# A change to a kernel

A Trainium2 kernel in raw Bass for eight cores. Each change is traced through the code before it is run; then its result is given, and at the end why.

## The inputs

From the reference program:

~~~python
kernel_name = 'mk_sandwich_d1_jaxref_1024_32bc75'
def setup_inputs(seed: int = 0):
    np.random.seed(seed)
    _w = jnp.asarray
    def _L0_attn_setup():
        import jax, jax.numpy as jnp
        import numpy as np
        D_MODEL = 1024
        NUM_HEADS = 16
        D_K = D_MODEL // NUM_HEADS
        key = jax.random.key(seed)
        k1, k2, k3, k4, k5 = jax.random.split(key, 5)
        scale = 1.0 / np.sqrt(D_MODEL)
        x = jax.random.normal(k1, (2, 8192, D_MODEL), dtype=jnp.float32)
        W_qkv = jax.random.normal(k2, (D_MODEL, 3 * D_MODEL), dtype=jnp.float32) * scale
        b_qkv = jax.random.normal(k3, (3 * D_MODEL,), dtype=jnp.float32) * 0.01
        W_out = jax.random.normal(k4, (D_MODEL, D_MODEL), dtype=jnp.float32) * scale
        b_out = jax.random.normal(k5, (D_MODEL,), dtype=jnp.float32) * 0.01
        return {'x': x, 'W_qkv': W_qkv, 'b_qkv': b_qkv, 'W_out': W_out, 'b_out': b_out}
    _L0_attn_in = _L0_attn_setup()
    def _L0_ffn_setup():
        import jax, jax.numpy as jnp
        import numpy as np
        NUM_EXPERTS = 8
        HIDDEN = 1024
        FFN = 4096
        BATCH = 2
        SEQ = 2048
        key = jax.random.key(seed)
        k_x, k_g, k_u, k_d = jax.random.split(key, 4)
        scale_in = 1.0 / np.sqrt(HIDDEN)
        scale_mid = 1.0 / np.sqrt(FFN)
        return {'hidden_states': jax.random.normal(k_x, (BATCH, SEQ, HIDDEN), dtype=jnp.float32), 'Wg': jax.random.normal(k_g, (NUM_EXPERTS, HIDDEN, FFN), dtype=jnp.float32) * scale_in, 'Wu': jax.random.normal(k_u, (NUM_EXPERTS, HIDDEN, FFN), dtype=jnp.float32) * scale_in, 'Wd': jax.random.normal(k_d, (NUM_EXPERTS, FFN, HIDDEN), dtype=jnp.float32) * scale_mid}
    _L0_ffn_in = _L0_ffn_setup()
    _d = {
        "L0_attn_x": _L0_attn_in["x"],
        "L0_attn_W_qkv": _L0_attn_in["W_qkv"],
        "L0_attn_b_qkv": _L0_attn_in["b_qkv"],
        "L0_attn_W_out": _L0_attn_in["W_out"],
        "L0_attn_b_out": _L0_attn_in["b_out"],
        "L0_ffn_Wg": _L0_ffn_in["Wg"],
        "L0_ffn_Wu": _L0_ffn_in["Wu"],
        "L0_ffn_Wd": _L0_ffn_in["Wd"],
    }
    _x0 = _d["L0_attn_x"]
    _d["L0_attn_x"] = jax.random.normal(jax.random.fold_in(jax.random.key(seed), 1), (1, 16384, 1024), dtype=_x0.dtype)
    del _x0
    return _d
~~~

## The kernel

This version passes the check below. Lines that stand in the diff are not repeated here, as marked.

~~~python
import numpy as np
from contextlib import ExitStack
import concourse.bass as bass
import concourse.mybir as mybir
from concourse.bass_utils import run_bass_kernel_spmd
F32 = mybir.dt.float32
BF16 = mybir.dt.bfloat16
AF = mybir.ActivationFunctionType
ALU = mybir.AluOpType
AX = mybir.AxisListType
NCORE = 8
T = 2048
NT = 16
D = 1024
NE = 8
FF = 4096
G = 512
NG = FF // G
NJ = T // 512
NGP = NE * NG
NQ = NGP * NJ
EPS = 1e-5
NU = T // 32
LAST = 76
# ... lines 25 to 35 stand in the diff
def l1_tile(i, after):
    g, r = divmod(i - after - 1, 4)
    return g + 8 if r == 0 and 0 <= g < 8 else None
def transposed_order():
    for g in range(4):
        yield ("l1", g)
    for g in range(4, 8):
        yield ("l1", g)
    for i in range(LAST):
        if i < NU:
            yield ("v", i)
        if 0 <= i - 2 < NU:
            yield ("p", i - 2)
        if l1_tile(i, 2) is not None:
            yield ("l1", l1_tile(i, 2))
        if tile_at(i, 15) is not None:
            yield ("l2", tile_at(i, 15))
RING = {key: n for n, key in enumerate(transposed_order())}
def block(q):
    if q < NQ - 1:
        return q // NJ, (q % NJ) * 512, 512
    return NGP - 1, T - 512 + 256 * (q - (NQ - 1)), 256
def d_pieces(q):
# ... lines 59 to 65 stand in the diff
    D_PREV[_n] = _at.get(d_slot(_n))
    _at[d_slot(_n)] = _n
def build():
    nc = bass.Bass("TRN2", target_bir_lowering=False)
    x_d = nc.dram_tensor("x", [T, D], F32, kind="ExternalInput").ap()
    wqkv_d = nc.dram_tensor("wqkv", [6, 128, 8, 512], F32, kind="ExternalInput").ap()
    bqkv_d = nc.dram_tensor("bqkv", [128, 24], F32, kind="ExternalInput").ap()
    wout_d = nc.dram_tensor("wout", [D, D], F32, kind="ExternalInput").ap()
    bout_d = nc.dram_tensor("bout", [D], F32, kind="ExternalInput").ap()
    wg_d = nc.dram_tensor("wg", [NE, D, FF], F32, kind="ExternalInput").ap()
    wu_d = nc.dram_tensor("wu", [NE, D, FF], F32, kind="ExternalInput").ap()
    wd_d = nc.dram_tensor("wd", [NE, FF, D], F32, kind="ExternalInput").ap()
    out_d = nc.dram_tensor("out", [T, D], F32, kind="ExternalOutput").ap()
    xsp_d = nc.dram_tensor("xspill", [T, D], F32, kind="Internal").ap()
    ctx = ExitStack()
    top = 16512
    def at(name, shape, dt, offset):
        return nc.alloc_sbuf_tensor_at(name, shape, dt, offset=offset)
    def new(name, shape, dt, nbytes):
        nonlocal top
        t = at(name, shape, dt, top)
        top += (nbytes + 31) // 32 * 32
        return t
    def sem(name):
        return ctx.enter_context(nc.semaphore(name))
    ident = new("ident", [128, 128], BF16, 256)
    mask8 = new("mask8", [128, 8], BF16, 16)
    maskb = new("maskb", [128, 512], BF16, 1024)
    ones1 = new("ones1", [1, 128], BF16, 256)
    bo_sb = new("bo_sb", [1, D], BF16, 2048)
    bq_sb = new("bq_sb", [128, 24], F32, 96)
    bqs = new("bqs", [128, 8], F32, 32)
    mhalf = new("mhalf", [128, 1], F32, 4)
    st6 = new("st6", [128, 3, 2, 12], F32, 288)
    mv = new("mv", [128, 3, 2, 2], F32, 48)
    rstd = new("rstd", [128, 3, 2], F32, 24)
    shift = new("shift", [128, NT], F32, 64)
    mvf = new("mvf", [128, NT, 2], F32, 128)
    rstdf = new("rstdf", [128, NT], F32, 64)
    bfin = new("bfin", [128, NT], F32, 64)
    nmx = new("nmx", [128, 3, 4], F32, 48)
    ssum = new("ssum", [128, 3, 4], F32, 48)
    rs = new("rs", [128, 3, 4], F32, 48)
    probs = new("probs", [128, 3, 512], BF16, 3072)
    pT = new("pT", [128, 2, 4, 128], BF16, 2048)
    v2 = new("v2", [128, 4, 4, 64], BF16, 2048)
    ln2tok = new("ln2tok", [128, D], BF16, 2048)
# ... lines 113 to 119 stand in the diff
    o = top
    ln1 = new("ln1", [128, 2, D], BF16, 4096)
    silb = at("silb", [128, 2, 512], BF16, o)
    o = top
    wout_sb = new("wout_sb", [128, 8, D], BF16, 16384)
    rel = at("rel", [128, 4, D], F32, o)
    o = top
    wqkv_sb = new("wqkv_sb", [128, 6, 8, 512], BF16, 49152)
    wg_b = at("wg_b", [128, 2, 8, G], BF16, o)
    wu_b = at("wu_b", [128, 2, 8, G], BF16, o + 16384)
    wd_b = at("wd_b", [128, 2, 4, D], BF16, o + 32768)
    o = top
    qT = new("qT", [128, 64, 128], BF16, 16384)
    kT = new("kT", [128, 64, 128], BF16, 16384)
# ... lines 134 to 139 stand in the diff
    ps_s = p_ctx.enter_context(nc.psum_tensor("ps_s", [128, 2, 4, 128], F32))
    ps_c = p_ctx.enter_context(nc.psum_tensor("ps_c", [128, 8, 64], F32))
    ps_o = p_ctx.enter_context(nc.psum_tensor("ps_o", [128, 512], F32))
    p_ctx.close()
    ps_d0 = ctx.enter_context(nc.psum_tensor("ps_d0", [128, 2, 512], F32))
# ... lines 145 to 154 stand in the diff
    s_wq = [sem(f"s_wq{n}") for n in range(6)]
# ... lines 156 to 162 stand in the diff
    s_vc = sem("s_vc")
    s_v = sem("s_v")
    s_g1 = sem("s_g1")
    s_stat = sem("s_stat")
    s_rstd = sem("s_rstd")
    s_l1n = sem("s_l1n")
    s_x1 = sem("s_x1")
    s_l2n = sem("s_l2n")
    s_trp = sem("s_trp")
    s_tre = sem("s_tre")
    s_qmm = sem("s_qmm")
    s_qev = sem("s_qev")
    s_omm = sem("s_omm")
    s_yev = sem("s_yev")
    s_sc = sem("s_sc")
    s_max = sem("s_max")
    s_exp = sem("s_exp")
    s_rec = sem("s_rec")
    s_prob = sem("s_prob")
    s_cmm = sem("s_cmm")
    s_cev = sem("s_cev")
# ... lines 184 to 189 stand in the diff
    s_bf = sem("s_bf")
# ... lines 191 to 206 stand in the diff
            y.dma_start(xsp_t[:, g], xr[:, g % 2]).then_inc(s_spill[g % 2], 16)
            if g + 2 < NT:
# ... lines 209 to 215 stand in the diff
        spill(1)
        load_in(15)
        for g in range(2, NT):
            spill(g)
        y.wait_ge(s_l2n, NT)
        y.wait_ge(s_omm, 2 * NT)
        y.wait_ge(s_spill[0], 16 * 8)
        y.wait_ge(s_spill[1], 16 * 8)
        for t in range(6):
            y.dma_start(rel_rows(t), xsp_t[:, t]).then_inc(s_rel[t % 6], 16)
        for t in range(14):
            y.wait_ge(s_fin, t + 1)
            if t + 6 < NT:
                y.dma_start(rel_rows(t + 6), xsp_t[:, t + 6]).then_inc(s_rel[t % 6], 16)
            y.dma_start(out_t[:, t], acc[:, t]).then_inc(s_out, 16)
        for t in range(14, NT):
            y.wait_ge(s_finv, t - 13)
# ... lines 233 to 253 stand in the diff
            nonlocal n_ln, n_g
            n_ln += 1
            n_g += 1
            g.wait_ge(s_stat, n_ln)
            g.tensor_scalar(dst, var, EPS, None, ALU.add).then_inc(s_g1, 1)
            g.wait_ge(s_g1, n_g)
# ... lines 260 to 278 stand in the diff
                g.wait_ge(s_rec, u + 1)
                pv = probs[:, u % 3].rearrange("p (g k) -> p g k", g=4)
                g.tensor_tensor(pv, pv, rs[:, u % 3].unsqueeze(2).broadcast_to([128, 4, 128]),
                                ALU.mult).then_inc(s_prob, 1)
            if tile_at(i, 13) is not None:
                std_of(2, tile_at(i, 13))
            if tile_at(i, 12) is not None:
# ... lines 286 to 298 stand in the diff
            g.wait_ge(s_rstd, n_ln)
            g.tensor_tensor(bfin[:, t:t + 1], mvf[:, t, 0:1], rstdf[:, t:t + 1], ALU.mult).then_inc(s_g1, 1)
            n_g += 1
            g.wait_ge(s_g1, n_g)
            g.tensor_tensor(bfin[:, t:t + 1], shift[:, t:t + 1], bfin[:, t:t + 1],
                            ALU.subtract).then_inc(s_bf, 1)
        def last_add(t):
            g.wait_ge(s_aff, t + 1)
            g.wait_ge(s_rel[t % 6], 16 * (t // 6 + 1))
            g.tensor_tensor(acc[:, t], acc[:, t], rel_rows(t), ALU.add).then_inc(s_fin, 1)
        for c in range(3):
            for t in range(4 * c, 4 * c + 4):
                last_bias(t)
            for t in range(4 * c, 4 * c + 4):
                last_add(t)
        last_bias(12)
        last_bias(13)
        last_add(12)
        last_bias(14)
        last_add(13)
        last_bias(15)
    def tensor(pe):
        def transpose8(key, src):
            b = RING[key]
            if b >= 2:
                pe.wait_ge(s_tre, b - 1)
            for k in range(8):
                tr = pe.transpose(ps_r[:, b % 2, k], src[:, k * 128:(k + 1) * 128], ident[:])
            tr.then_inc(s_trp, 1)
        def ln1_t(g):
            pe.wait_ge(s_l1n, g + 1)
            transpose8(("l1", g), ln1[:, g % 2])
# ... lines 331 to 338 stand in the diff
                pe.wait_ge(s_wq[k // 4], 16)
            if n >= 2:
                pe.wait_ge(s_qev, n - 1)
            for kd in range(8):
                mm = pe.matmul(ps_q[:, n % 2], wqkv_sb[:, k // 4, kd, (k % 4) * 128:(k % 4 + 1) * 128],
                               ln1T[:, c % 2, kd], start=(kd == 0), stop=(kd == 7))
            mm.then_inc(s_qmm, 1)
        def score(u):
# ... lines 347 to 353 stand in the diff
            for j in range(4):
                mm = pe.matmul(ps_s[:, u % 2, j], qT[half, 4 * w + j], kT[half, 4 * w + j],
                               start=False, stop=(j == 3))
            mm.then_inc(s_sc, 1)
        def v_t(u):
            c, w = divmod(u, 16)
            half = slice(64 * (c % 2), 64 * (c % 2) + 64)
            b = RING[("v", u)]
            pe.wait_ge(s_tre, b - 1)
            for j in range(4):
                tr = pe.transpose(ps_r[:, b % 2, j, 0:64], vT[half, 4 * w + j],
                                  ident[half, 64 * (c % 2):64 * (c % 2) + 64])
            tr.then_inc(s_trp, 1)
        def p_t(u):
            b = RING[("p", u)]
            pe.wait_ge(s_tre, b - 1)
            pe.wait_ge(s_prob, u + 1)
            for j in range(4):
                tr = pe.transpose(ps_r[:, b % 2, j], probs[:, u % 3, j * 128:(j + 1) * 128], ident[:])
            tr.then_inc(s_trp, 1)
        def context(u):
            pe.wait_ge(s_tre, RING[("p", u)] + 1)
            if u % 2 == 0 and u >= 2:
                pe.wait_ge(s_cev, u // 2)
            for j in range(4):
                for par in range(2):
                    mm = pe.matmul(ps_c[64 * par:64 * par + 64, 4 * (u % 2) + j], v2[:, u % 4, j],
                                   pT[:, u % 2, j, 64 * par:64 * par + 64], start=True, stop=True)
            mm.then_inc(s_cmm, 1)
        def out_proj(g, half):
            if half == 0:
                pe.wait_ge(s_cev, 2 * g + 2)
                if g == 0:
                    pe.wait_ge(s_wo, 16)
                    pe.wait_ge(s_bo, 16)
            if 2 * g + half >= 1:
                pe.wait_ge(s_yev, 2 * g + half)
            pe.matmul(ps_o[:], ones1[:], bo_sb[:, half * 512:(half + 1) * 512], start=True, stop=False)
            for k in range(8):
# ... lines 393 to 398 stand in the diff
            par = gp % 2
# ... lines 400 to 452 stand in the diff
                context(i - 3)
            if tile_at(i, 9) is not None:
                out_proj(tile_at(i, 9), 0)
            if tile_at(i, 11) is not None:
# ... lines 457 to 476 stand in the diff
            a.wait_ge(s_qmm, n + 1)
            if k == 0 and c >= 2:
                a.wait_ge(s_trp, RING[("v", 16 * (c - 1) - 1)] + 1)
            for par in range(2):
                src = ps_q[64 * par:64 * par + 64, n % 2].rearrange("p (g t) -> p g t", t=8)
                h = 8 * par + pair
                bias = bqs if kind == 0 else bq_sb
                ev = a.activation(dst[base:base + 64, :, h * 8:h * 8 + 8], src, AF.Identity,
                                  bias=bias[64 * par:64 * par + 64, k:k + 1], scale=0.125 if kind == 0 else 1.0)
            ev.then_inc(s_qev, 1)
        def exps(u):
            a.wait_ge(s_max, u + 1)
            if u >= 3:
                a.wait_ge(s_trp, RING[("p", u - 3)] + 1)
            for j in range(4):
                ex = a.activation(probs[:, u % 3, j * 128:(j + 1) * 128], ps_s[:, u % 2, j], AF.Exp,
                                  bias=nmx[:, u % 3, j:j + 1], scale=1.0, accum_out=ssum[:, u % 3, j:j + 1])
            ex.then_inc(s_exp, 1)
        def y_out(g, half):
            a.wait_ge(s_omm, 2 * g + half + 1)
            if g >= 1 and half == 0:
                a.wait_ge(s_x1, g)
            a.activation(ybuf[:, half * 512:(half + 1) * 512], ps_o[:], AF.Identity).then_inc(s_yev, 1)
        def silu(c):
            a.wait_ge(s_gmm, c + 1)
            if c >= 2:
# ... lines 503 to 527 stand in the diff
                    affine(4 * (q - (NQ - 2)) + kh)
        for t in range(12, NT):
            affine(t)
    def vector(v):
        n_v = 0
        n_ln = 0
        def step(ins):
            nonlocal n_v
            n_v += 1
            ins.then_inc(s_v, 1)
        def statistics(kind, t, src, dst=None):
            v.bn_stats(st6[:, kind, t % 2, 0:6], src[:, 0:512])
            step(v.bn_stats(st6[:, kind, t % 2, 6:12], src[:, 512:1024]))
            v.wait_ge(s_v, n_v)
            v.bn_aggr(mv[:, kind, t % 2] if dst is None else dst, st6[:, kind, t % 2]).then_inc(s_stat, 1)
        def rstd_wait():
            nonlocal n_ln
# ... lines 545 to 556 stand in the diff
            if g >= 2:
                v.wait_ge(s_trp, RING[("l1", g - 2)] + 1)
            v.tensor_scalar(ln1[:, g % 2], rows(g), mv[:, 0, g % 2, 0:1], rstd[:, 0, g % 2:g % 2 + 1],
                            ALU.subtract, ALU.mult).then_inc(s_l1n, 1)
        def l1_evac(g):
# ... lines 562 to 568 stand in the diff
            v.wait_ge(s_yev, 2 * g + 2)
            statistics(1, g, ybuf)
        def residual(g):
            rstd_wait()
            v.wait_ge(s_xr[g % 2], 16 * (g // 2 + 1))
            v.scalar_tensor_tensor(xr[:, g % 2], ybuf[:], rstd[:, 1, g % 2:g % 2 + 1], xr[:, g % 2],
                                   ALU.mult, ALU.add).then_inc(s_x1, 1)
            v.tensor_scalar(shift[:, g:g + 1], mv[:, 1, g % 2, 0:1], rstd[:, 1, g % 2:g % 2 + 1], -1.0,
                            ALU.mult, ALU.mult)
            v.wait_ge(s_x1, g + 1)
            statistics(2, g, xr[:, g % 2])
        def l2_norm(g):
            rstd_wait()
            if g >= 1:
                v.wait_ge(s_trp, RING[("l2", g - 1)] + 1)
            v.tensor_scalar(ln2tok[:], xr[:, g % 2], mv[:, 2, g % 2, 0:1], rstd[:, 2, g % 2:g % 2 + 1],
                            ALU.subtract, ALU.mult).then_inc(s_l2n, 1)
        def l2_evac(g):
            v.wait_ge(s_trp, RING[("l2", g)] + 1)
            v.tensor_copy(ln2T[:, :, g * 128:(g + 1) * 128], ps_r[:, RING[("l2", g)] % 2]).then_inc(s_tre, 1)
        def row_max(u):
            v.wait_ge(s_sc, u + 1)
            v.tensor_reduce(nmx[:, u % 3], ps_s[:, u % 2], AX.X, ALU.max, negate=True).then_inc(s_max, 1)
        def recip(u):
            v.wait_ge(s_exp, u + 1)
            v.reciprocal(rs[:, u % 3], ssum[:, u % 3]).then_inc(s_rec, 1)
        def v_evac(u):
            v.wait_ge(s_trp, RING[("v", u)] + 1)
            if u >= 4:
                v.wait_ge(s_cmm, u - 3)
            v.tensor_copy(v2[:, u % 4], ps_r[:, RING[("v", u)] % 2, 0:4, 0:64]).then_inc(s_tre, 1)
        def p_evac(u):
            v.wait_ge(s_trp, RING[("p", u)] + 1)
            if u >= 2:
                v.wait_ge(s_cmm, u - 1)
            v.tensor_copy(pT[:, u % 2], ps_r[:, RING[("p", u)] % 2, 0:4]).then_inc(s_tre, 1)
        def c_evac(m):
            g, half = divmod(m, 2)
            v.wait_ge(s_cmm, 2 * m + 2)
            if g >= 3:
                v.wait_ge(s_omm, 2 * (g - 2))
            v.tensor_copy(ctxT[:, g % 3, :, half * 64:(half + 1) * 64].rearrange("p k (j t) -> p j k t", t=8),
# ... lines 611 to 623 stand in the diff
            dst = acc[:, 4 * jj + m // 2, (m % 2) * 512:(m % 2 + 1) * 512]
            v.wait_ge(s_dmm, n + 1)
            if gp == 0:
                v.tensor_copy(dst, ps_d[d_slot(n)]).then_inc(s_acc, 1)
            else:
                v.tensor_add(dst, ps_d[d_slot(n)], dst).then_inc(s_acc, 1)
        def last_stats(t):
            v.wait_ge(s_acc, 8 * (NQ - 4) + 2 * t + 2)
            statistics(0, t, acc[:, t], mvf[:, t])
        def last_add(t):
            v.wait_ge(s_aff, t + 1)
# ... lines 635 to 658 stand in the diff
                p_evac(i - 2)
            if l1_tile(i, 2) is not None:
                l1_evac(l1_tile(i, 2))
            if tile_at(i, 15) is not None:
                l2_evac(tile_at(i, 15))
            if tile_at(i, 14) is not None:
                l2_norm(tile_at(i, 14))
            if l1_tile(i, 1) is not None:
                l1_norm(l1_tile(i, 1))
            if tile_at(i, 13) is not None:
                residual(tile_at(i, 13))
            if tile_at(i, 12) is not None:
# ... lines 671 to 682 stand in the diff
            for n in d_pieces(q - 1):
                accumulate(n)
                if n >= 8 * (NQ - 4) and n % 2 == 1:
                    last_stats((n - 8 * (NQ - 4)) // 2)
        for t in range(14, NT):
            last_add(t)
    with nc.Block() as blk:
        blk.gpsimd(gpsimd)
        blk.vector(vector)
        blk.tensor(tensor)
        blk.scalar(scalar)
        blk.sync(sync)
    ctx.close()
    return nc
_cache = {}
def kernel(L0_attn_x, L0_attn_W_qkv, L0_attn_b_qkv, L0_attn_W_out, L0_attn_b_out,
           L0_ffn_Wg, L0_ffn_Wu, L0_ffn_Wd):
    if 'nc' not in _cache:
        _cache['nc'] = build()
    nc = _cache['nc']
    x = np.ascontiguousarray(np.asarray(L0_attn_x, dtype=np.float32).reshape(NCORE * T, D))
    wqkv = np.asarray(L0_attn_W_qkv, dtype=np.float32).reshape(D, 16, 3, 64).transpose(0, 2, 1, 3)
    wqkv = np.ascontiguousarray(wqkv.reshape(8, 128, 6, 512).transpose(2, 1, 0, 3))
    bqkv = np.asarray(L0_attn_b_qkv, dtype=np.float32).reshape(16, 3, 64).transpose(1, 0, 2)
    bqkv = np.ascontiguousarray(bqkv.reshape(24, 128).T)
    wout = np.ascontiguousarray(np.asarray(L0_attn_W_out, dtype=np.float32))
    bout = np.ascontiguousarray(np.asarray(L0_attn_b_out, dtype=np.float32))
    wg = np.ascontiguousarray(np.asarray(L0_ffn_Wg, dtype=np.float32))
    wu = np.ascontiguousarray(np.asarray(L0_ffn_Wu, dtype=np.float32))
    wd = np.ascontiguousarray(np.asarray(L0_ffn_Wd, dtype=np.float32))
    in_maps = []
    for c in range(NCORE):
        in_maps.append({
            "x": np.ascontiguousarray(x[c * T:(c + 1) * T]),
            "wqkv": wqkv, "bqkv": bqkv, "wout": wout, "bout": bout,
            "wg": wg, "wu": wu, "wd": wd,
        })
    res = run_bass_kernel_spmd(nc, in_maps, core_ids=list(range(NCORE)))
    out = np.concatenate([r["out"] for r in res.results], axis=0)
    return out.reshape(1, NCORE * T, D)
~~~

## The check

Each version is built for the chip and then run in the instruction-level simulator with its race detector on. The run must end, and the outputs must be finite and agree with the reference within bounds. A version can fail by a data race, a semaphore race, a deadlock, NaN or inf, wrong values, a read of memory that it has not written, or a refusal by the build. The simulator fills memory that was never written with NaN and refuses most reads of bytes that still belong to an earlier tile. The race detector takes semaphore waits and drains, with what follows from them, as order. Queue order serves between TensorE's matmuls and transposes, except in the row-tile case below; on another engine it does not order a compute instruction's write after an earlier compute instruction's read, whatever the distance. It also counts as data races, when nothing orders them, two engines on one PSUM bank and 32-partition quadrant, reads included; two matmuls from different row tiles of one tiling mode into one bank and quadrant; and two Pool instructions in which different Q7 cores both read or both write the same 16 partitions, the cores being counted from each operand's start partition. A wait on an engine's compute instruction covers its earlier compute instructions. Most reads of SBUF or PSUM bytes last written under another tensor's name are refused, padding included.

## Change 1, to the kernel above

~~~diff
--- before.py
+++ after.py
@@ -25,11 +25,18 @@
 NEG = -1e30
 def l1_at(g):
     return 1 + 4 * (g - 8)
+QKV_START = ([(0, k) for k in range(8)] + [(1, k) for k in range(4)] + [(0, k) for k in range(8, 12)]
+             + [(1, k) for k in range(4, 8)] + [(0, k) for k in range(12, 24)])
 def qkv_pieces(i):
     c, u = divmod(i, 16)
+    if c == 0:
+        return [(1, 8 + u)]
     if c >= NJ - 1:
         return []
-    return [24 * (c + 1) + n for n in range(24 * u // 16, 24 * (u + 1) // 16)]
+    return [(c + 1, n) for n in range(24 * u // 16, 24 * (u + 1) // 16)]
+QKV_ORDER = QKV_START + [p for i in range(NU) for p in qkv_pieces(i)]
+QKV_AT = {p: n for n, p in enumerate(QKV_ORDER)}
+QKV_DONE = [1 + max(QKV_AT[c, k] for k in range(24)) for c in range(NJ)]
 def tile_at(i, first):
     g, r = divmod(i - first, 4)
     return g if r == 0 and 0 <= g < NT else None
@@ -59,7 +66,9 @@
     n = 8 * q if q < NQ else 8 * q - 4
     return range(n, n + (8 if q < NQ - 1 else 4))
 def d_slot(n):
-    return 2 + n % 2 if n < 8 else n % 4
+    return 4 + n % 4 if n < 16 else n % 4
+def early(i):
+    return divmod(i - 48, 2) if 48 <= i < 64 else None
 D_PREV = {}
 _at = {}
 for _n in range(8 * NQ):
@@ -113,7 +122,9 @@
     ybuf = new("ybuf", [128, D], F32, 4096)
     ctxT = new("ctxT", [128, 3, 8, 128], BF16, 6144)
     xr = new("xr", [128, 2, D], F32, 8192)
+    o = top
     ln2T = new("ln2T", [128, 8, T], BF16, 32768)
+    xst = at("xst", [128, 4, D], F32, o)
     o = top
     xin = new("xin", [128, 2, D], F32, 8192)
     hbuf = at("hbuf", [128, 2, 4, 512], BF16, o)
@@ -134,6 +145,9 @@
     vT = new("vT", [128, 64, 128], BF16, 16384)
     ln1T = new("ln1T", [128, 2, 8, 512], BF16, 16384)
     acc = at("acc", [128, NT, D], F32, o)
+    tbuf = at("tbuf", [128, 512], F32, o + 49152)
+    abuf = at("abuf", [128, 512], F32, o + 51200)
+    hbx = at("hbx", [128, 4, 512], BF16, o + 53248)
     p_ctx = ExitStack()
     ps_r = p_ctx.enter_context(nc.psum_tensor("ps_r", [128, 2, 8, 128], BF16))
     ps_q = p_ctx.enter_context(nc.psum_tensor("ps_q", [128, 2, 512], F32))
@@ -145,10 +159,11 @@
     ps_g = ctx.enter_context(nc.psum_tensor("ps_g", [128, 2, 512], F32))
     ps_u = ctx.enter_context(nc.psum_tensor("ps_u", [128, 2, 512], F32))
     ps_d1 = ctx.enter_context(nc.psum_tensor("ps_d1", [128, 2, 512], F32))
-    ps_d = [ps_d0[:, 0], ps_d0[:, 1], ps_d1[:, 0], ps_d1[:, 1]]
+    ps_d = [ps_d0[:, 0], ps_d0[:, 1], ps_d1[:, 0], ps_d1[:, 1], ps_g[:, 0], ps_g[:, 1], ps_u[:, 0], ps_u[:, 1]]
     x_t = x_d.rearrange("(t p) d -> p t d", p=128)
     xsp_t = xsp_d.rearrange("(t p) d -> p t d", p=128)
     out_t = out_d.rearrange("(t p) d -> p t d", p=128)
+    s_xst = [sem(f"s_xst{n}") for n in range(4)]
     s_xin = [sem("s_xin0"), sem("s_xin1")]
     s_xr = [sem("s_xr0"), sem("s_xr1")]
     s_spill = [sem("s_spill0"), sem("s_spill1")]
@@ -156,7 +171,9 @@
     s_bq = sem("s_bq")
     s_wo = sem("s_wo")
     s_bo = sem("s_bo")
-    s_wf = [sem("s_wf0"), sem("s_wf1")]
+    s_wg = [sem("s_wg0"), sem("s_wg1")]
+    s_wu = [sem("s_wu0"), sem("s_wu1")]
+    s_wd = [sem("s_wd0"), sem("s_wd1")]
     s_rel = [sem(f"s_rel{n}") for n in range(6)]
     s_out = sem("s_out")
     s_gc = sem("s_gc")
@@ -184,6 +201,7 @@
     s_gmm = sem("s_gmm")
     s_umm = sem("s_umm")
     s_sil = sem("s_sil")
+    s_a = sem("s_a")
     s_h = sem("s_h")
     s_dmm = sem("s_dmm")
     s_acc = sem("s_acc")
@@ -191,16 +209,18 @@
     s_aff = sem("s_aff")
     s_fin = sem("s_fin")
     s_finv = sem("s_finv")
+    def hid(q):
+        return hbx if q == 2 else hbuf[:, q % 2]
     def rel_rows(t):
         return xr[:, t % 6] if t % 6 < 2 else rel[:, t % 6 - 2]
     def sync(y):
         y.dma_start(xr[:, 0], x_t[:, 0]).then_inc(s_xr[0], 16)
-        y.dma_start(xr[:, 1], x_t[:, 1]).then_inc(s_xr[1], 16)
         y.dma_start(xin[:, 0], x_t[:, 2]).then_inc(s_xin[0], 16)
-        y.dma_start(xin[:, 1], x_t[:, 3]).then_inc(s_xin[1], 16)
-        y.dma_start(bq_sb[:], bqkv_d).then_inc(s_bq, 16)
+        y.wait_ge(s_wq[0], 16)
+        y.dma_start(xst[:, 0], x_t[:, 4]).then_inc(s_xst[0], 16)
+        y.dma_start(xst[:, 2], x_t[:, 6]).then_inc(s_xst[2], 16)
         def load_in(g):
-            y.wait_ge(s_l1n, g - 1)
+            y.wait_ge(s_l1n, g - 1 if g >= 10 else g - 5)
             y.dma_start(xin[:, g % 2], x_t[:, g]).then_inc(s_xin[g % 2], 16)
         def spill(g):
             y.wait_ge(s_x1, g + 1)
@@ -209,7 +229,8 @@
                 y.wait_ge(s_l2n, g + 1)
                 y.wait_ge(s_spill[g % 2], 16 * (g // 2 + 1))
                 y.dma_start(xr[:, g % 2], x_t[:, g + 2]).then_inc(s_xr[g % 2], 16)
-        for g in range(4, 14):
+        y.wait_ge(s_wq[5], 16)
+        for g in range(8, 14):
             load_in(g)
         spill(0)
         load_in(14)
@@ -233,21 +254,14 @@
             y.dma_start(out_t[:, t], acc[:, t]).then_inc(s_out, 16)
         y.wait_ge(s_out, 16 * NT)
     def gpsimd(g):
-        for n in range(6):
-            g.dma_start(wqkv_sb[:, n], wqkv_d[n]).then_inc(s_wq[n], 16)
-            if n == 0:
-                g.memset(ident[:], 0.0).then_inc(s_gc, 1)
-                g.memset(mask8[:], NEG).then_inc(s_gc, 1)
-                g.memset(mhalf[:], -0.5)
-                g.wait_ge(s_gc, 2)
-                g.affine_select(out=ident[:], in_=ident[:], compare_op=ALU.not_equal, fill=1.0, base=0,
-                                pattern=[[-1, 128]], channel_multiplier=1).then_inc(s_gc, 1)
-                for m in range(16):
-                    g.wait_ge(s_gc, 3 + m)
-                    g.affine_select(out=mask8[:], in_=mask8[:], compare_op=ALU.not_equal, fill=0.0, base=-8 * m,
-                                    pattern=[[-1, 8]], channel_multiplier=1).then_inc(s_gc, 1)
-        g.dma_start(bo_sb[:], bout_d[None, :]).then_inc(s_bo, 16)
-        g.dma_start(wout_sb[:], wout_d.rearrange("(k p) e -> p k e", p=128)).then_inc(s_wo, 16)
+        g.memset(ident[:], 0.0).then_inc(s_gc, 1)
+        g.memset(mask8[:], NEG).then_inc(s_gc, 1)
+        g.memset(mhalf[:], -0.5)
+        g.wait_ge(s_gc, 2)
+        g.affine_select(out=ident[:], in_=ident[:], compare_op=ALU.not_equal, fill=1.0, base=0,
+                        pattern=[[-1, 128]], channel_multiplier=1).then_inc(s_gc, 1)
+        g.wait_ge(s_xin[0], 16)
+        g.dma_start(wqkv_sb[:, 0], wqkv_d[0]).then_inc(s_wq[0], 16)
         n_ln = 0
         n_g = 0
         def std(dst, var):
@@ -260,19 +274,32 @@
             g.tensor_tensor(dst, dst, mhalf[:], ALU.pow).then_inc(s_rstd, 1)
         def std_of(kind, t):
             std(rstd[:, kind, t % 2:t % 2 + 1], mv[:, kind, t % 2, 1:2])
-        def weights(gp):
-            par = gp % 2
+        def load_g(gp):
             e, gi = divmod(gp, NG)
-            if gp >= 2:
-                g.wait_ge(s_dmm, 32 * (gp - 1))
-            g.dma_start(wg_b[:, par], wg_d[e].rearrange("(k p) f -> p k f", p=128)[
-                :, :, gi * G:(gi + 1) * G]).then_inc(s_wf[par], 16)
-            g.dma_start(wu_b[:, par], wu_d[e].rearrange("(k p) f -> p k f", p=128)[
-                :, :, gi * G:(gi + 1) * G]).then_inc(s_wf[par], 16)
-            g.dma_start(wd_b[:, par], wd_d[e].rearrange("(k p) f -> p k f", p=128)[
-                :, gi * 4:(gi + 1) * 4, :]).then_inc(s_wf[par], 16)
-        for t in range(8):
+            g.dma_start(wg_b[:, gp % 2], wg_d[e].rearrange("(k p) f -> p k f", p=128)[
+                :, :, gi * G:(gi + 1) * G]).then_inc(s_wg[gp % 2], 16)
+        def load_u(gp):
+            e, gi = divmod(gp, NG)
+            g.dma_start(wu_b[:, gp % 2], wu_d[e].rearrange("(k p) f -> p k f", p=128)[
+                :, :, gi * G:(gi + 1) * G]).then_inc(s_wu[gp % 2], 16)
+        def load_d(gp):
+            e, gi = divmod(gp, NG)
+            g.dma_start(wd_b[:, gp % 2], wd_d[e].rearrange("(k p) f -> p k f", p=128)[
+                :, gi * 4:(gi + 1) * 4, :]).then_inc(s_wd[gp % 2], 16)
+        def columns_read(n):
+            g.wait_ge(s_qmm, QKV_AT[3, 4 * n + 3] + 1)
+        for t in range(4):
             std_of(0, t)
+        for n in range(1, 6):
+            g.dma_start(wqkv_sb[:, n], wqkv_d[n]).then_inc(s_wq[n], 16)
+        for m in range(16):
+            g.wait_ge(s_gc, 3 + m)
+            g.affine_select(out=mask8[:], in_=mask8[:], compare_op=ALU.not_equal, fill=0.0, base=-8 * m,
+                            pattern=[[-1, 8]], channel_multiplier=1).then_inc(s_gc, 1)
+        for t in range(4, 8):
+            std_of(0, t)
+        g.dma_start(bo_sb[:], bout_d[None, :]).then_inc(s_bo, 16)
+        g.dma_start(wout_sb[:], wout_d.rearrange("(k p) e -> p k e", p=128)).then_inc(s_wo, 16)
         for i in range(LAST):
             if 0 <= i - 1 < NU:
                 u = i - 1
@@ -286,13 +313,20 @@
                 std_of(1, tile_at(i, 12))
             if l1_tile(i, 0) is not None:
                 std_of(0, l1_tile(i, 0))
-            if i == 48:
-                g.wait_ge(s_qmm, 96)
-                weights(0)
-            if i == 52:
-                weights(1)
+            if i in (36, 39):
+                columns_read((i - 36) // 3)
+                load_g((i - 36) // 3)
+            if i in (42, 45):
+                columns_read(2 + (i - 42) // 3)
+                load_u((i - 42) // 3)
+            if i in (47, 50):
+                columns_read(4 + (i - 47) // 3)
+                load_d((i - 47) // 3)
         for gp in range(2, NGP):
-            weights(gp)
+            g.wait_ge(s_dmm, 32 * (gp - 1))
+            load_g(gp)
+            load_u(gp)
+            load_d(gp)
         def last_bias(t):
             nonlocal n_g
             std(rstdf[:, t:t + 1], mvf[:, t, 1:2])
@@ -331,8 +365,8 @@
         def ln2_t(g):
             pe.wait_ge(s_l2n, g + 1)
             transpose8(("l2", g), ln2tok[:])
-        def project(n):
-            c, k = divmod(n, 24)
+        def project(c, k):
+            n = QKV_AT[c, k]
             if k == 0:
                 pe.wait_ge(s_tre, RING[("l1", 4 * c + 3)] + 1)
             if c == 0 and k % 4 == 0:
@@ -347,7 +381,9 @@
             c, w = divmod(u, 16)
             half = slice(64 * (c % 2), 64 * (c % 2) + 64)
             if w == 0:
-                pe.wait_ge(s_qev, 24 * (c + 1))
+                pe.wait_ge(s_qev, QKV_DONE[c])
+                if c == 0:
+                    pe.wait_ge(s_vc, 2)
             if u >= 2:
                 pe.wait_ge(s_exp, u - 1)
             pe.matmul(ps_s[:, u % 2].rearrange("p a b -> p (a b)"), ident[:], maskb[:], start=True, stop=False)
@@ -393,6 +429,22 @@
                 mm = pe.matmul(ps_o[:], ctxT[:, g % 3, k], wout_sb[:, k, half * 512:(half + 1) * 512],
                                start=False, stop=(k == 7))
             mm.then_inc(s_omm, 1)
+        def half_piece(c, up):
+            q, kh = divmod(c, 4)
+            if kh == 0 and not up:
+                pe.wait_ge(s_tre, RING[("l2", 4 * q + 3)] + 1)
+            if c == 0:
+                pe.wait_ge(s_qev, 96)
+                pe.wait_ge((s_wu if up else s_wg)[0], 16)
+            elif up:
+                pe.wait_ge(s_h, c)
+            else:
+                pe.wait_ge(s_a, c)
+            w = wu_b if up else wg_b
+            for kd in range(8):
+                mm = pe.matmul(ps_g[:, up], w[:, 0, kd, kh * 128:(kh + 1) * 128],
+                               ln2T[:, kd, q * 512:(q + 1) * 512], start=(kd == 0), stop=(kd == 7))
+            mm.then_inc(s_umm if up else s_gmm, 1)
         def gate_up(q, kh):
             gp, t0, nt = block(q)
             jj = t0 // 512
@@ -400,53 +452,65 @@
             toks = slice(t0, t0 + nt)
             c = 4 * q + kh
             if kh == 0 and jj == 0:
-                pe.wait_ge(s_wf[par], 48 * (gp // 2 + 1))
+                pe.wait_ge(s_wg[par], 16 * (gp // 2 + 1))
             if kh == 0 and gp == 0:
                 pe.wait_ge(s_tre, RING[("l2", 4 * jj + 3)] + 1)
-            if c == 0:
-                pe.wait_ge(s_qev, 96)
+            if c == 8:
+                pe.wait_ge(s_a, 8)
                 pe.wait_ge(s_exp, NU)
-            if c >= 2:
-                pe.wait_ge(s_sil, c - 1)
-                pe.wait_ge(s_h, c - 1)
+            if c in (12, 13):
+                pe.wait_ge(s_acc, 16)
+            pe.wait_ge(s_sil, c - 1)
+            pe.wait_ge(s_h, c - 1)
             for kd in range(8):
                 mm = pe.matmul(ps_g[:, c % 2, 0:nt], wg_b[:, par, kd, kh * 128:(kh + 1) * 128], ln2T[:, kd, toks],
                                start=(kd == 0), stop=(kd == 7))
             mm.then_inc(s_gmm, 1)
+            if kh == 0 and jj == 0:
+                pe.wait_ge(s_wu[par], 16 * (gp // 2 + 1))
             for kd in range(8):
                 mm = pe.matmul(ps_u[:, c % 2, 0:nt], wu_b[:, par, kd, kh * 128:(kh + 1) * 128], ln2T[:, kd, toks],
                                start=(kd == 0), stop=(kd == 7))
             mm.then_inc(s_umm, 1)
-        def down(q):
+        def down_piece(q, m):
+            n = d_pieces(q)[m]
             par = block(q)[0] % 2
-            pe.wait_ge(s_h, 4 * (q + 1))
-            if q == 0:
+            if m == 0:
+                pe.wait_ge(s_h, 4 * (q + 1))
+                if q % 4 == 0:
+                    pe.wait_ge(s_wd[par], 16 * (q // 8 + 1))
+            if n == 0:
+                pe.wait_ge(s_h, 12)
+            if n == 16:
+                pe.wait_ge(s_tre, len(RING))
                 pe.wait_ge(s_cev, NU // 2)
                 pe.wait_ge(s_yev, 2 * NT)
-            if q == 1:
-                pe.wait_ge(s_tre, len(RING))
-            for m, n in enumerate(d_pieces(q)):
-                if D_PREV[n] is not None:
-                    pe.wait_ge(s_acc, D_PREV[n] + 1)
-                for kh in range(4):
-                    mm = pe.matmul(ps_d[d_slot(n)], hbuf[:, q % 2, kh, (m // 2) * 128:(m // 2 + 1) * 128],
-                                   wd_b[:, par, kh, (m % 2) * 512:(m % 2 + 1) * 512],
-                                   start=(kh == 0), stop=(kh == 3))
-                mm.then_inc(s_dmm, 1)
-        pe.wait_ge(s_gc, 19)
-        pe.wait_ge(s_vc, 1)
+            if D_PREV[n] is not None:
+                pe.wait_ge(s_acc, D_PREV[n] + 1)
+            for kh in range(4):
+                mm = pe.matmul(ps_d[d_slot(n)], hid(q)[:, kh, (m // 2) * 128:(m // 2 + 1) * 128],
+                               wd_b[:, par, kh, (m % 2) * 512:(m % 2 + 1) * 512],
+                               start=(kh == 0), stop=(kh == 3))
+            mm.then_inc(s_dmm, 1)
+        def down(q):
+            for m in range(len(d_pieces(q))):
+                down_piece(q, m)
+        pe.wait_ge(s_gc, 3)
         for g in range(4):
             ln1_t(g)
-        for n in range(24):
-            project(n)
-            if n in (6, 10, 14, 18):
-                ln1_t(4 + (n - 6) // 4)
+        for c, k in QKV_START:
+            if (c, k) == (1, 0):
+                for g in range(4, 8):
+                    ln1_t(g)
+            project(c, k)
         for i in range(LAST):
             if i < NU:
                 score(i)
                 v_t(i)
-            for n in qkv_pieces(i):
-                project(n)
+            for c, k in qkv_pieces(i):
+                project(c, k)
+            if early(i) is not None:
+                half_piece(*early(i))
             if 0 <= i - 2 < NU:
                 p_t(i - 2)
             if 0 <= i - 3 < NU:
@@ -457,20 +521,22 @@
                 out_proj(tile_at(i, 11), 1)
             if l1_tile(i, 2) is not None:
                 ln1_t(l1_tile(i, 2))
-            if i == 72:
-                down(0)
             if tile_at(i, 15) is not None:
                 ln2_t(tile_at(i, 15))
-            if 64 <= i < 72:
-                gate_up((i - 64) // 4, i % 4)
-        for q in range(2, NQ + 1):
+            if 64 <= i < 68:
+                gate_up(2, i - 64)
+            if 68 <= i < 76:
+                n = 2 * (i - 68)
+                down_piece(n // 8, n % 8)
+                down_piece(n // 8, n % 8 + 1)
+        for q in range(3, NQ + 1):
             for kh in range(4):
                 gate_up(q, kh)
             down(q - 1)
         down(NQ)
     def scalar(a):
-        def evacuate(n):
-            c, k = divmod(n, 24)
+        def evacuate(c, k):
+            n = QKV_AT[c, k]
             kind, pair = divmod(k, 8)
             base = 64 * (c % 2)
             dst = (qT, kT, vT)[kind]
@@ -503,25 +569,46 @@
                 a.wait_ge(s_h, c - 1)
             nt = block(c // 4)[2]
             a.activation(silb[:, c % 2, 0:nt], ps_g[:, c % 2, 0:nt], AF.Silu).then_inc(s_sil, 1)
+        def tanh(c):
+            a.wait_ge(s_gmm, c + 1)
+            if c >= 1:
+                a.wait_ge(s_a, c)
+            a.activation(tbuf[:], ps_g[:, 0], AF.Tanh, scale=0.5).then_inc(s_sil, 1)
+        def c_evac(m):
+            g, half = divmod(m, 2)
+            a.wait_ge(s_cmm, 2 * m + 2)
+            a.wait_ge(s_omm, 2 * (g - 2))
+            a.activation(ctxT[:, g % 3, :, half * 64:(half + 1) * 64].rearrange("p k (j t) -> p j k t", t=8),
+                         ps_c[:].rearrange("p j (k t) -> p j k t", t=8), AF.Identity).then_inc(s_cev, 1)
         def affine(t):
             a.wait_ge(s_bf, t + 1)
             a.activation(acc[:, t], acc[:, t], AF.Identity, bias=bfin[:, t:t + 1],
                          scale=rstdf[:, t:t + 1]).then_inc(s_aff, 1)
+        a.dma_start(xr[:, 1], x_t[:, 1]).then_inc(s_xr[1], 16)
+        a.dma_start(xin[:, 1], x_t[:, 3]).then_inc(s_xin[1], 16)
+        a.dma_start(bq_sb[:], bqkv_d).then_inc(s_bq, 16)
+        a.wait_ge(s_wq[0], 16)
+        a.dma_start(xst[:, 1], x_t[:, 5]).then_inc(s_xst[1], 16)
+        a.dma_start(xst[:, 3], x_t[:, 7]).then_inc(s_xst[3], 16)
         a.wait_ge(s_vc, 1)
-        for n in range(24):
-            evacuate(n)
+        for c, k in QKV_START:
+            evacuate(c, k)
         for i in range(LAST):
             if i < NU:
                 exps(i)
-            for n in qkv_pieces(i):
-                evacuate(n)
+            for c, k in qkv_pieces(i):
+                evacuate(c, k)
             if tile_at(i, 9) is not None:
                 y_out(tile_at(i, 9), 0)
             if tile_at(i, 11) is not None:
                 y_out(tile_at(i, 11), 1)
-            if 64 <= i < 72:
-                silu(i - 64)
-        for q in range(2, NQ + 1):
+            if i % 2 == 1 and 24 <= (i - 5) // 2 < NU // 2:
+                c_evac((i - 5) // 2)
+            if early(i) is not None and not early(i)[1]:
+                tanh(early(i)[0])
+            if 64 <= i < 68:
+                silu(i - 56)
+        for q in range(3, NQ + 1):
             for kh in range(4):
                 silu(4 * q + kh)
                 if q >= NQ - 2:
@@ -545,12 +632,14 @@
             n_ln += 1
             v.wait_ge(s_rstd, n_ln)
         def rows(g):
-            return xr[:, g] if g < 2 else xin[:, g % 2]
+            return xr[:, g] if g < 2 else xst[:, g - 4] if 4 <= g < 8 else xin[:, g % 2]
         def l1_stats(g):
             if g < 2:
                 v.wait_ge(s_xr[g], 16)
+            elif 4 <= g < 8:
+                v.wait_ge(s_xst[g - 4], 16)
             else:
-                v.wait_ge(s_xin[g % 2], 16 * (g // 2))
+                v.wait_ge(s_xin[g % 2], 16 * (g // 2 if g < 4 else g // 2 - 2))
             statistics(0, g, rows(g))
         def l1_norm(g):
             rstd_wait()
@@ -562,7 +651,7 @@
             c = g // 4
             v.wait_ge(s_trp, RING[("l1", g)] + 1)
             if c >= 2:
-                v.wait_ge(s_qmm, 24 * (c - 1))
+                v.wait_ge(s_qmm, QKV_DONE[c - 2])
             v.tensor_copy(ln1T[:, c % 2, :, (g % 4) * 128:(g % 4 + 1) * 128],
                           ps_r[:, RING[("l1", g)] % 2]).then_inc(s_tre, 1)
         def y_stats(g):
@@ -611,13 +700,23 @@
                           ps_c[:].rearrange("p j (k t) -> p j k t", t=8)).then_inc(s_cev, 1)
         def hmul(c):
             q, kh = divmod(c, 4)
-            if kh == 0 and q >= 2:
+            if kh == 0 and q >= 3:
                 v.wait_ge(s_dmm, 8 * (q - 1))
             v.wait_ge(s_umm, c + 1)
             v.wait_ge(s_sil, c + 1)
             nt = block(q)[2]
-            v.tensor_tensor(hbuf[:, q % 2, kh, 0:nt], silb[:, c % 2, 0:nt], ps_u[:, c % 2, 0:nt],
+            v.tensor_tensor(hid(q)[:, kh, 0:nt], silb[:, c % 2, 0:nt], ps_u[:, c % 2, 0:nt],
                             ALU.mult).then_inc(s_h, 1)
+        def gate_mul(c):
+            v.wait_ge(s_sil, c + 1)
+            if c >= 1:
+                v.wait_ge(s_h, c)
+            v.scalar_tensor_tensor(abuf[:], tbuf[:], 1.0, ps_g[:, 0], ALU.add, ALU.mult).then_inc(s_a, 1)
+        def up_mul(c):
+            q, kh = divmod(c, 4)
+            v.wait_ge(s_umm, c + 1)
+            v.wait_ge(s_a, c + 1)
+            v.scalar_tensor_tensor(hid(q)[:, kh], abuf[:], 0.5, ps_g[:, 1], ALU.mult, ALU.mult).then_inc(s_h, 1)
         def accumulate(n):
             q, m = divmod(n, 8)
             gp, jj = divmod(q, NJ)
@@ -635,24 +734,42 @@
             v.wait_ge(s_rel[t % 6], 16 * (t // 6 + 1))
             v.tensor_add(acc[:, t], acc[:, t], rel_rows(t)).then_inc(s_finv, 1)
         v.memset(ones1[:], 1.0)
+        l1_stats(0)
+        l1_stats(1)
+        l1_norm(0)
+        l1_stats(2)
+        l1_norm(1)
+        l1_evac(0)
+        l1_stats(3)
+        l1_norm(2)
+        l1_evac(1)
         v.wait_ge(s_bq, 16)
-        v.tensor_scalar_mul(bqs[:], bq_sb[:, 0:8], 0.125)
+        v.tensor_scalar_mul(bqs[:], bq_sb[:, 0:8], 0.125).then_inc(s_vc, 1)
+        l1_norm(3)
+        l1_evac(2)
+        l1_evac(3)
+        for g in range(4, 8):
+            l1_stats(g)
+            if g > 4:
+                l1_evac(g - 1)
+            l1_norm(g)
+        l1_evac(7)
         v.wait_ge(s_gc, 19)
         v.tensor_copy(maskb[:].rearrange("p (a t) -> p a t", t=8),
                       mask8[:].unsqueeze(1).broadcast_to([128, 64, 8])).then_inc(s_vc, 1)
-        for g in range(8):
-            l1_stats(g)
-            l1_norm(g)
-            if g >= 1:
-                l1_evac(g - 1)
-        l1_evac(7)
         for i in range(LAST):
-            if i % 2 == 1 and 0 <= (i - 5) // 2 < NU // 2:
+            if i % 2 == 1 and 0 <= (i - 5) // 2 < 24:
                 c_evac((i - 5) // 2)
             if i < NU:
                 row_max(i)
             if 0 <= i - 1 < NU:
                 recip(i - 1)
+            if early(i - 1) is not None:
+                c, up = early(i - 1)
+                if up:
+                    up_mul(c)
+                else:
+                    gate_mul(c)
             if i < NU:
                 v_evac(i)
             if 0 <= i - 2 < NU:
@@ -671,12 +788,12 @@
                 y_stats(tile_at(i, 12))
             if l1_tile(i, 0) is not None:
                 l1_stats(l1_tile(i, 0))
-            if 64 <= i < 72:
-                hmul(i - 64)
-            if 72 <= i < 76:
-                accumulate(2 * (i - 72))
-                accumulate(2 * (i - 72) + 1)
-        for q in range(2, NQ + 2):
+            if 64 <= i < 68:
+                hmul(i - 56)
+            if 68 <= i < 76:
+                accumulate(2 * (i - 68))
+                accumulate(2 * (i - 68) + 1)
+        for q in range(3, NQ + 2):
             if q <= NQ:
                 for kh in range(4):
                     hmul(4 * q + kh)
~~~

### Trace

1. Hunks in order.
 - QKV order: `QKV_START`, `QKV_ORDER`, `QKV_AT` and `QKV_DONE` replace index n; `s_qmm`/`s_qev` counts follow.
 - `d_slot` uses slots 4 to 7 for n < 16; `early(i)` covers i = 48 to 63.
 - `xst` lies over `ln2T`; `tbuf`, `abuf`, `hbx` lie over `acc`/`ln1T`; `ps_d` gains the `ps_g`/`ps_u` banks.
 - Semaphores: `s_xst`, `s_a`, and `s_wf` split into `s_wg`, `s_wu`, `s_wd`.
 - Sync and scalar queues share the first loads; `load_in` starts at 8.
 - Pool: setup reordered, weight loads at i = 36 to 50.
 - PE: `half_piece`, `gate_up`, `down_piece`, new start order.
 - Scalar: `tanh`, and `c_evac` for m ≥ 24.
 - Vector: `gate_mul`, `up_mul`, `c_evac` only for m < 24, new start order.

2. QKV count. `QKV_START` has 8+4+4+4+12 = 32 pieces: all 24 of c = 0 and (1,0..7). Trips 0 to 15 add (1,8..23), trips 16 to 31 add c = 2, trips 32 to 47 add c = 3. The total is 96, so `pe.wait_ge(s_qev, 96)` at i = 48 is met by trip 47. PE and scalar walk the same list.

3. First loads. `xst` rows 4 to 7 are each loaded on their own semaphore, and `l1_stats` waits for `s_xst[g - 4]`. Are the bytes free when `ln2T` is written? `l2_evac(0)` waits `s_trp` of ("l2",0), behind PE's waits on `s_l1n` up to 8, which cover `l1_norm(7)`. `load_in(8)` waits `s_l1n` 3, so row 2 has left `xin[:, 0]`; `l1_stats(8)` then waits 16*(4-2) = 32, the second load. These agree.

4. Start order on vector. `l1_stats(2)` rewrites `mv[:, 0, 0]` after `l1_norm(0)` has read it. Is that write ordered? Its `bn_aggr` follows `v.wait_ge(s_v, n_v)` on a `bn_stats` issued after `l1_norm(0)`, and a wait on an engine's instruction covers earlier ones. PE's l1 4 to 7 come before (1,0), in `RING` order. `pe.wait_ge(s_gc, 3)` covers `ident`; `s_vc` 2 covers `maskb` before score 0, and `s_vc` 1 covers `bqs` before the evacuations.

5. Weight loads. `columns_read(0)` waits for project (3,3), done at trip 34; the load is at i = 36. `wg_b` slot 0 is exactly `wqkv_sb` piece 0 (8192 bytes), and c = 3 is its last reader. `columns_read(5)` waits for (3,23), trip 47, and is issued at i = 50. No cycle arises here.

6. Overlay on `acc`. Offset 49152 is `ln1T` slot 0, last read by c = 2 projections; tanh(0) follows `s_gmm` 1, which follows `s_qev` 96. `acc` tiles 12 and 13 come with n = 24 and up, whose `s_dmm` follows down(2), the last reader of `hbx`. This closes.

7. PSUM. Allocation gives `ps_g` the two `ps_q` banks, `ps_u` the `ps_s` banks, `ps_d0` the `ps_r` banks. `half_piece` writes `ps_g[:, 0]` after `s_a` c and `ps_g[:, 1]` after `s_h` c. `gate_mul` waits for `s_sil` c+1, so tanh and `gate_mul` do not read bank 2 together. `gate_up(2, 0)` waits `s_exp` 64 before `ps_u`. Down pieces n < 16 wait `s_h` 12, and c = 12, 13 wait `s_acc` 16. These match the Trainium skill's rule in its PSUM page that two engines must not touch one bank and quadrant at once.

8. Context evacuation, counts. Vector runs `c_evac` for `(i - 5) // 2 < 24`: m = 0 at i = 5, m = 23 at i = 51. It contributes 24 increments of `s_cev`. Scalar runs m = 24 at i = 53, up to m = 31 at i = 67. Can the two engines' increments mix? m = 24 waits `s_cmm` 50, and PE's context(48) already waited `s_cev` 24, so vector's share is finished first. There is no semaphore race.

9. Context evacuation, position. Scalar's trip is exps, evacuate, `y_out(tile_at(i, 9), 0)`, `y_out(tile_at(i, 11), 1)`, then `c_evac((i - 5) // 2)`. Does a `y_out` ahead of `c_evac` depend on it? At i = 53, `tile_at(53, 9)`: 53 - 9 = 44 = 4*11, so g = 11. `y_out(11, 0)` waits `a.wait_ge(s_omm, 2 * g + half + 1)` = 23.
 The PE raises `s_omm` once per `out_proj`: (10,0) at i = 49 and (10,1) at i = 51 bring it to 22. The 23rd is `out_proj(11, 0)` at i = 53.
 PE's trip 53 issues `context(i - 3)` = context(50) before `out_proj(tile_at(i, 9), 0)`. u = 50 is even, so `pe.wait_ge(s_cev, u // 2)` asks for 25. Vector supplies only 24; the 25th is `c_evac(24)`, which scalar reaches only after `y_out(11, 0)`.

10. Is there any way out? Scalar's instruction stream waits in order on `s_omm` 23 and cannot reach `c_evac(24)`. PE waits in order on `s_cev` 25 and cannot reach `out_proj(11, 0)`. No other line increments `s_cev` or `s_omm`. In the earlier code vector evacuated m = 24 at the head of its trip 53, with no `y_out` wait before it. The circle is closed on every schedule.

11. Remaining places. The scalar's `tanh` comes after `c_evac` in the trip and its gate piece is issued earlier on PE. `up_mul` and `gate_mul` run one trip behind PE. Later trips of the same pattern (i = 57, 61, 65) would meet the same circle.

12. Weighing. The overlays, PSUM banks and counts traced are ordered. The circle in steps 9 and 10 is certain: PE stands at context(50) for `s_cev` 25, scalar at `y_out(11, 0)` for `s_omm` 23, and vector and Pool then run dry behind them. The expected first failure is a deadlock in trip 53.

Verdict before the run: it deadlocks (chance of passing: 3 in 100).

### Result

The version deadlocked.

~~~text
DeadlockException: Deadlock detected!
simulate(): machine quiescent with 5 timeline(s) still parked — deadlock:
  Core 0: PE waits for ACT, ACT waits for PE.
  Core 0: PE is stuck at I-12414 (EventSemaphore, just before kernel.py:416): s_cev (Sem153) is 24 and must be >= 25. ACT I-42721 (Activation, kernel.py:581) would add 1, but comes 5 instructions after I-42716, where ACT is stuck; 7 more instructions would add to it.
  Core 0: ACT is stuck at I-42716 (EventSemaphore, just before kernel.py:565): s_omm (Sem145) is 22 and must be >= 23. PE I-12433 (Matmult, kernel.py:429) would add 1, but comes 19 instructions after I-12414, where PE is stuck; 9 more instructions would add to it.
  Core 0: SP is stuck at I-46008 (EventSemaphore, just before kernel.py:231): s_l2n (Sem140) is 10 and must be >= 11. DVE I-1886 (TensorScalarPtr, kernel.py:673) would add 1, but comes 15 instructions after I-1871, where DVE is stuck; 5 more instructions would add to it.
  Core 0: DVE is stuck at I-1871 (EventSemaphore, just before kernel.py:680): s_sc (Sem147) is 54 and must be >= 55. PE I-12439 (Matmult, kernel.py:391) would add 1, but comes 25 instructions after I-12414, where PE is stuck; 9 more instructions would add to it.
  Core 0: PL is stuck at I-409 (EventSemaphore, just before kernel.py:308): s_rec (Sem150) is 53 and must be >= 54. DVE I-1874 (Reciprocal, kernel.py:683) would add 1, but comes 3 instructions after I-1871, where DVE is stuck; 10 more instructions would add to it.
~~~

## Trying a fix

Steps 9 and 10: PE wants `s_cev` 25 (has 24), ACT wants `s_omm` 23 (has 22). `c_evac` must precede both `y_out` calls. The printed `down_piece` hides another: for q = 256 it awaits 16*33 = 528 on `s_wd[1]`, whose 32 loads give 512.

~~~diff
--- before.py
+++ after.py
@@ -478,5 +478,5 @@
             if m == 0:
                 pe.wait_ge(s_h, 4 * (q + 1))
-                if q % 4 == 0:
+                if q % 4 == 0 and q < NQ:
                     pe.wait_ge(s_wd[par], 16 * (q // 8 + 1))
             if n == 0:
@@ -599,10 +599,10 @@
             for c, k in qkv_pieces(i):
                 evacuate(c, k)
+            if i % 2 == 1 and 24 <= (i - 5) // 2 < NU // 2:
+                c_evac((i - 5) // 2)
             if tile_at(i, 9) is not None:
                 y_out(tile_at(i, 9), 0)
             if tile_at(i, 11) is not None:
                 y_out(tile_at(i, 11), 1)
-            if i % 2 == 1 and 24 <= (i - 5) // 2 < NU // 2:
-                c_evac((i - 5) // 2)
             if early(i) is not None and not early(i)[1]:
                 tanh(early(i)[0])
~~~

At trip 53 `c_evac(24)` needs only `s_cmm` 50, from trip 52, and `exps(53)` needs a score issued ahead of context(50), so `s_cev` reaches 25 before `y_out(11, 0)`. The same holds at the later odd trips. The half block q = 256 reuses the weights that q = 252 waited for, so its wait can go. The remaining risk is a race or wrong value after trip 53, which the first run never reached; the PSUM hand-overs recount as ordered. Chance of passing: 86 in 100.

The patched version passed the check.

The run confirms that both edits together end without a deadlock and with right values; neither was run alone, nor the version on a chip. The patch cures the circle by order and drops a count that no load supplies; the change keeps its overlays and ACT's share of the context evacuation. The forecast's "needs only `s_cmm` 50" is false: `c_evac(24)` also waits for `s_omm` 20, which `out_proj(9, 1)` supplies in trip 47.

## Why change 1 failed

The rule is the code's own order: a stream stopped at a wait cannot reach its later increment. Before the change vector evacuated every m at the head of its trip, and no wait ahead of `c_evac(24)` in that stream needed `s_omm` 23 or `s_cev` 25.

The second rule is arithmetic: a wait may not ask for more than all increments give. The old `s_wf` wait stood in `gate_up` under `kh == 0 and jj == 0`, which the last half block never meets, since its `jj` is 3. `q % 4 == 0` lets that block in. This second deadlock rests on the count alone: no printed message shows it, since the first run stopped before it.

A chip would hang likewise: the Trainium skill's hang page names unsatisfiable semaphore waits as a usual cause.

The trace in hindsight. The verdict was right, and steps 9 and 10 decided it. Step 10 is false in "No other line increments `s_cev`": vector's `c_evac` also ends in `.then_inc(s_cev, 1)`, but its calls stop at m = 23, as step 8 counted. Step 11's list of i = 57, 61 and 65 is short: the odd trips between, from 55 to 63, close the same circle through `y_out(g, 1)` and `out_proj(g, 1)`.

The first run ended in trip 53 and so tested nothing of the later overlays and banks; the patched version ran them and passed. The trace listed `s_wd` but never counted its last wait, so step 12's "counts traced are ordered" left a second deadlock unseen.

To carry over. When work moves to another engine's queue, check every wait ahead of its new place for one that needs its own increment, directly or through another engine; when a semaphore is split, count the last wait against the total of its increments.
